# A change to a kernel

A Trainium2 kernel in raw Bass. Each change is traced through the code before it is run; then its result is given, and at the end why.

## The inputs

From the reference program:

~~~python
kernel_name = 'mk_seq_postln_d1_jaxref_r4_309a5f'
~~~

The reference program's inputs, by name, type and shape:

~~~text
L0_attn_x: float32 [8, 512, 256]
L0_attn_in_proj_w: float32 [512, 256]
L0_attn_in_proj_b: float32 [512]
L0_attn_conv_w: float32 [256, 1, 4]
L0_attn_conv_b: float32 [256]
L0_attn_bc_w: float32 [32, 256]
L0_attn_bc_b: float32 [32]
L0_attn_dt_w: float32 [256, 256]
L0_attn_dt_b: float32 [256]
L0_attn_A_log: float32 [256, 16]
L0_attn_D: float32 [256]
L0_attn_out_w: float32 [256, 256]
L0_attn_out_b: float32 [256]
L0_attn_ln_g: float32 [256]
L0_attn_ln_b: float32 [256]
L0_ffn_router_weight: float32 [8, 256]
L0_ffn_router_bias: float32 [8]
L0_ffn_gate_up_proj: float32 [8, 1024, 256]
L0_ffn_gate_up_proj_bias: float32 [8, 1024]
L0_ffn_down_proj: float32 [8, 256, 512]
L0_ffn_down_proj_bias: float32 [8, 256]
~~~

## The kernel

This version passes the check below. Parts that the changes do not touch are left out, as marked.

~~~python
from contextlib import ExitStack
import numpy as np
import concourse.bass as bass
from concourse import mybir
F32 = mybir.dt.float32
F32R = mybir.dt.float32r
BF16 = mybir.dt.bfloat16
U32 = mybir.dt.uint32
I32 = mybir.dt.int32
ALU = mybir.AluOpType
ACT = mybir.ActivationFunctionType
AX = mybir.AxisListType
P = 128
SEQS, LEN, D = 8, 512, 256
TOKENS = SEQS * LEN
STATE, TAPS = 16, 4
HALVES = D // P
CHPG = P // STATE
GROUPS = D // CHPG
# ... lines 20 to 23 left out
E, TOPK, INNER = 8, 4, 512
ALPHA, LIMIT = 1.702, 7.0
TILE = 512
SUBS = TILE // P
ROW = 272
COL_TOKEN, COL_WEIGHT = D, D + 1
QUEUE = TOKENS + TILE
CH = INNER // P
KD = D // P
W_GU, W_D, W_B = KD * 2 * INNER, CH * D, 2 * CH + D
W_ALL = W_GU + W_D + W_B
class Seq:
    def __init__(self, half, off):
        self.off, self.half = off, half
        self.n = 2 * half + off
        self.p = off % 2
        self.use = half + off // 2
    def at(self, d):
        return Seq(self.half, self.off + d)
class Round:
# ... lines 44 to 58 left out
    def block(self, name):
        before = sum(len(Round(Seq(0, i), i).blocks()) for i in range(Round.FIRST, self.like))
# ... lines 61 to 63 left out
def rounds(eng):
    lo, hi = Round.LOOP.start, Round.LOOP.stop
    for i in range(Round.FIRST, lo):
        yield Round(Seq(0, i), i)
    with eng.Fori(lo // 2, hi // 2) as half:
        for off in range(2):
            yield Round(Seq(half, lo % 2 + off), lo + off)
    for i in range(hi, Round.LAST + 1):
        yield Round(Seq(0, i), i)
# ... lines 73 to 90 left out
TILES = TOKENS * TOPK // TILE + E
PLANNED = TILES + 2
CONSTANTS = constants()
class Steps:
    def __init__(self, eng, sem, use, per):
        self.eng, self.sem, self.base, self.per, self.k = eng, sem, use * per, per, 0
    def then(self, ins):
        self.k += 1
        ins.then_inc(self.sem, 1)
        self.eng.wait_ge(self.sem, self.base + self.k)
    def step(self, ins):
        self.k += 1
        k = self.k
        ins.then_inc(self.sem, 1)
        yield
        self.eng.wait_ge(self.sem, self.base + k)
def weave(*chains):
    chains = list(chains)
    while chains:
        for c in list(chains):
            if next(c, "end") == "end":
                chains.remove(c)
NW = 2 * D + D + D + 2 * STATE
SMALL = (("wr", KD, E), ("gather", 4, 32), ("ident", P), ("lower", E, E), ("upper", E, E), ("slot", TOPK, E),
         ("queue", E), ("spill", SUBS), ("token", TT), ("rate", GROUPS), ("b_in", 4), ("b_conv", HALVES),
         ("b_dt", HALVES), ("skip", HALVES), ("b_bc", 2), ("taps", HALVES, TAPS), ("ln_g", D), ("ln_b", D),
# ... lines 117 to 119 left out
        build(nc, ctx, ins, out)
def build(nc, ctx, ins, out):
    def sem(name):
        return ctx.enter_context(nc.semaphore(name))
    def sb(name, *shape, dt=F32, at=ctx):
        return at.enter_context(nc.sbuf_tensor(name, [P, *shape], dt))
    def part(tensor, at, *shape):
        n = int(np.prod(shape))
        letters = "abc"[:len(shape)]
        text = f"p ({' '.join(letters)}) -> p {' '.join(letters)}"
        return tensor[:, at:at + n].rearrange(text, **dict(zip(letters, shape)))
    def ps(name, cols, at=ctx):
        return at.enter_context(nc.psum_tensor(name, [P, cols], F32))
    queues = nc.dram_tensor("queues", [E * QUEUE + TILE, ROW], F32).ap()
    total = nc.dram_tensor("total", [TOKENS + TILE, D], F32).ap()
    GU = KD * 2 * INNER
    NWE = GU + CH * D
    total_rows = total[0:TOKENS, :].rearrange("(s t p) d -> s p t d", t=TT, p=P)
    out_rows = out.rearrange("s (t p) d -> s p t d", p=P)
    base = sb("base", E)
    small = sb("small", sum(int(np.prod(shape)) for _, *shape in SMALL))
    at, small_parts = 0, {}
    for name, *shape in SMALL:
        small_parts[name] = part(small, at, *shape)
        at += int(np.prod(shape))
    (wr, gather, ident, lower, upper, slot, c_queue, c_spill, token, rate, b_in, b_conv, b_dt, skip, b_bc, tap, ln_g,
     ln_b, b_router) = small_parts.values()
    scrap = sb("scrap", 3)
    neg_half = sb("neg_half", TT)
    expert_i = sb("expert_i", PLANNED, dt=I32)
    row_i = sb("row_i", PLANNED, dt=I32)
    base_i = sb("base_i", E, dt=I32)
    pairs_i = sb("pairs_i", 1, dt=I32)
# ... lines 153 to 158 stand in the diff
    w_hi = sb("w_hi", KD, NW, dt=F32R, at=one)
    w_lo = sb("w_lo", KD, NW, dt=F32R, at=one)
    bc_hi = sb("bc_hi", KD, 2, P, dt=F32R, at=one)
    bc_lo = sb("bc_lo", KD, 2, P, dt=F32R, at=one)
    pick = sb("pick", 8, P, dt=F32R, at=one)
    taps = sb("taps", HALVES * TAPS, P, at=one)
    bo_hi = sb("bo_hi", D, dt=F32R, at=one)
    bo_lo = sb("bo_lo", D, dt=F32R, at=one)
    ones_r = sb("ones_r", P, dt=F32R, at=one)
    before = sb("before", P, dt=BF16, at=one)
    ones = sb("ones", P, dt=BF16, at=one)
    A = KD * LEN
    xt = part(first_raw, 0, KD, LEN)
    xt_hi = part(first_wh, 0, KD, LEN)
    xt_lo = part(first_wh, A, KD, LEN)
    x = sb("x", TT, D, at=one)
    xpad = part(first_raw, 2 * A, HALVES, TAPS - 1 + LEN)
    xc = [sb(f"xc{i}", HALVES, LEN, at=one) for i in range(2)]
    sg = [sb(f"sg{i}", HALVES, LEN, at=one) for i in range(2)]
    xc_hi = part(first_wh, 2 * A, KD, LEN)
    xc_lo = part(first_wl, 0, KD, LEN)
    relu = part(first_raw, A, HALVES, LEN)
    expo = sb("expo", HALVES, LEN, at=one)
    rest = sb("rest", HALVES, LEN, at=one)
    dt_st = [part(first_wl, A, 2 * HALVES, LEN), sb("dt_st1", 2 * HALVES, LEN, dt=F32R, at=one)]
    u_st = [sb(f"u_st{i}", 2 * HALVES, LEN, dt=F32R, at=one) for i in range(2)]
    b_rep = [sb(f"b_rep{i}", LEN, at=one) for i in range(2)]
    c_rep = [sb(f"c_rep{i}", LEN, at=one) for i in range(2)]
    decay = [sb(f"decay{i}", 2, LEN, at=one) for i in range(2)]
    state = [sb(f"state{i}", 2, LEN, at=one) for i in range(4)]
    read = [sb(f"read{i}", 4, LEN, at=one) for i in range(2)]
    y = sb("y", HALVES, LEN, at=one)
    y_hi = sb("y_hi", HALVES, LEN, dt=F32R, at=one)
    y_lo = sb("y_lo", HALVES, LEN, dt=F32R, at=one)
    z = sb("z", TT, D, at=one)
# ... lines 194 to 198 left out
    x1t = sb("x1t", KD, LEN, at=one)
# ... lines 200 to 216 left out
    s_const, s_raw = sem("s_const"), sem("s_raw")
    s_set_dve, s_set_act, s_set_pool = sem("s_set_dve"), sem("s_set_act"), sem("s_set_pool")
    s_xt, s_x = sem("s_xt"), sem("s_x")
    bank_full = [sem(f"bank_full{i}") for i in range(2)]
    bank_read = [sem(f"bank_read{i}") for i in range(2)]
    s_xt_hi, s_xt_lo, s_silu, s_xc_hi, s_xc_lo = (sem(n) for n in ("s_xt_hi", "s_xt_lo", "s_silu", "s_xc_hi", "s_xc_lo"))
    s_exp, s_log, s_rest0, s_rest, s_sum, s_dt, s_u = (sem(n) for n in ("s_exp", "s_log", "s_rest0", "s_rest", "s_sum", "s_dt", "s_u"))
    s_hi, s_lo = sem("s_hi"), sem("s_lo")
    s_pdt, s_pu, s_decay, s_bu, s_state, s_read, s_quad = (sem(n) for n in ("s_pdt", "s_pu", "s_decay", "s_bu", "s_state", "s_read", "s_quad"))
    s_skip, s_y, s_y_hi, s_y_lo = (sem(n) for n in ("s_skip", "s_y", "s_y_hi", "s_y_lo"))
    s_norm, s_rstd, s_normed1, s_scaled, s_x1 = (sem(n) for n in ("s_norm", "s_rstd", "s_normed1", "s_scaled", "s_x1"))
    s_route, s_rexp, s_chosen, s_index = (sem(n) for n in ("s_route", "s_rexp", "s_chosen", "s_index"))
    s_scrap = sem("s_scrap")
    s_left = sem("s_left")
    s_scat = [sem(f"s_scat{i}") for i in range(2)]
    s_total = [sem(f"s_total{i}") for i in range(2)]
    s_stats, s_residual = sem("s_stats"), sem("s_residual")
# ... lines 234 to 237 left out
    c_before, c_ones, b_out = state[0][:, 0, 0:P], state[0][:, 0, P:2 * P], state[0][0:1, 0, 2 * P:2 * P + D]
# ... lines 239 to 241 left out
    def after(eng, s, n):
        if not isinstance(n, int) or n > 0:
            eng.wait_ge(s, n)
# ... lines 245 to 253 left out
    c_tile, past = part(flat(expo[:, :, :]), 0, PLANNED, E), part(flat(expo[:, :, :]), PLANNED * E, 2, PLANNED, E)
# ... lines 255 to 258 left out
    pad = part(read[0][:, :, :].rearrange("p a b -> p (a b)"), 0, SUBS, ROW)
    raw_w, wh, wl, xq = [first_raw], [first_wh], [first_wl], [first_rows]
    s_rows = [sem(f"s_rows{i}") for i in range(2)]
    s_tr, s_tok, s_share = sem("s_tr"), sem("s_tok"), sem("s_share")
    s_ends = sem("s_ends")
    s_tload, s_plan, s_tables, s_pad = sem("s_tload"), sem("s_plan"), sem("s_tables"), sem("s_pad")
    s_w = [sem(f"s_w{i}") for i in range(2)]
    s_wh, s_wl, s_bias = sem("s_wh"), sem("s_wl"), sem("s_bias")
    s_gu, s_down = sem("s_gu"), sem("s_down")
# ... lines 268 to 271 left out
    def plan(dve):
        dve.wait_ge(s_tload, 16)
        steps = Steps(dve, s_plan, 0, 15)
        dve.memset(one_row[:, :], 1.0)
        steps.then(dve.tensor_tensor(used[:, :], base[:, :], c_queue[:, :], ALU.subtract))
        steps.then(dve.tensor_scalar(used_i[:, :], used[:, :], float(TILE - 1), None, ALU.add))
        steps.then(dve.tensor_scalar(used_i[:, :], used_i[:, :], TILE.bit_length() - 1, None, ALU.arith_shift_right))
        steps.then(dve.tensor_copy(tiles_e[:, :], used_i[:, :]))
        steps.then(dve.tensor_tensor_scan(upto[:, :], one_row[:, :], tiles_e[:, :], 0.0, ALU.mult, ALU.add))
        steps.then(dve.tensor_tensor(first[:, :], upto[:, :], tiles_e[:, :], ALU.subtract))
        dve.tensor_scalar(t_valid[:, :], c_tile[:, :, 0], upto[:, E - 1:E], None, ALU.is_lt)
        dve.tensor_scalar(pairs_f[:, :], upto[:, E - 1:E], -1.0, None, ALU.add)
        for i, edge in enumerate((upto, first)):
            last = dve.tensor_tensor(past[:, i, :, :], edge[:, :].unsqueeze(1).broadcast_to([P, PLANNED, E]),
                                     c_tile[:, :, :], ALU.is_le)
        steps.then(last)
        dve.tensor_copy(pairs_i[:, :], pairs_f[:, :])
        dve.tensor_reduce(t_expert[:, :], past[:, 0, :, :], AX.X, ALU.add)
        steps.then(dve.tensor_tensor(past[:, 1, :, :], past[:, 1, :, :],
                                     first[:, :].unsqueeze(1).broadcast_to([P, PLANNED, E]), ALU.mult))
        dve.tensor_scalar(pairs_i[:, :], pairs_i[:, :], 1, None, ALU.arith_shift_right)
        dve.tensor_scalar(t_expert[:, :], t_expert[:, :], float(E - 1), None, ALU.min)
        steps.then(dve.tensor_reduce(t_start[:, :], past[:, 1, :, :], AX.X, ALU.max))
        dve.tensor_copy(expert_i[:, :], t_expert[:, :])
        dve.tensor_scalar(t_expert[:, :], t_expert[:, :], float(QUEUE), float(-E * QUEUE), ALU.mult, ALU.add)
        steps.then(dve.tensor_tensor(t_row[:, :], c_tile[:, :, 0], t_start[:, :], ALU.subtract))
        steps.then(dve.tensor_scalar(t_row[:, :], t_row[:, :], float(TILE), None, ALU.mult))
        steps.then(dve.tensor_tensor(t_row[:, :], t_row[:, :], t_expert[:, :], ALU.add))
        steps.then(dve.tensor_tensor(t_row[:, :], t_row[:, :], t_valid[:, :], ALU.mult))
        steps.then(dve.tensor_scalar(t_row[:, :], t_row[:, :], float(E * QUEUE), None, ALU.add))
        steps.then(dve.tensor_copy(row_i[:, :], t_row[:, :]))
        assert steps.k == steps.per, steps.k
        dve.memset(scrap[:, 0:1], 0.0).then_inc(s_tables, 1)
    def copy_weights(act, t, part):
# ... lines 306 to 331 stand in the diff
        sp.dma_start(queues[E * QUEUE:, :].rearrange("(p a) c -> p a c", a=SUBS), pad[:, :, :]).then_inc(s_pad, 16)
        sp.dma_start(total[TOKENS:, :].rearrange("(p a) d -> p a d", a=SUBS), pad[:, :, 0:D]).then_inc(s_pad, 16)
    def write_ends(sp, some):
        for e in some:
            row = sp.value_load(base_i[0:1, e:e + 1], min_val=e * QUEUE, max_val=e * QUEUE + TOKENS)
            sp.dma_start(queues[bass.ds(row, TILE), :].rearrange("(p a) c -> p a c", a=SUBS), pad[:, :, :]).then_inc(s_pad, 16)
    def pe_stage1(pe):
        pe.wait_ge(s_const, SETUP)
        pe.wait_ge(s_set_dve, 2)
        def block(r, name):
            bank, n = r.block(name)
            after(pe, bank_read[bank], n - 1)
            return p_bank[bank], bank_full[bank]
        def product(out, hi, lo, rhs_hi, rhs_lo, stop=True):
            for k in range(KD):
                for n, (a, b) in enumerate(((hi, rhs_hi), (hi, rhs_lo), (lo, rhs_hi))):
                    mm = pe.matmul(out, a(k), b(k), start=(k == 0 and n == 0),
                                   stop=(k == KD - 1 and n == 2 and stop))
            return mm
        def weight(at, n, part):
            return lambda k: part[:, k, at:at + n]
        def project(r, m):
            bank, done = block(r, f"in{m}")
            if m == 0:
                pe.wait_ge(s_xt_hi, r.s.at(1).n + 1)
                pe.wait_ge(s_xt_lo, r.s.at(1).n + 1)
            at = IN + m * P
            product(bank[:, :], weight(at, P, w_hi), weight(at, P, w_lo),
                    lambda k: xt_hi[:, k, :], lambda k: xt_lo[:, k, :]).then_inc(done, 1)
        def convolve(r, h, some):
            if 0 in some:
                bank, _ = block(r, f"cv{h}")
# ... lines 364 to 366 left out
            for j in some:
                mm = pe.matmul(p_bank[b][:, :], taps[:, TAPS * h + j, :], xpad[:, h, j:j + LEN],
                               start=(j == 0), stop=(j == TAPS - 1))
            if TAPS - 1 in some:
                mm.then_inc(bank_full[b], 1)
# ... lines 372 to 377 left out
        def replicate(s, t):
# ... lines 379 to 383 left out
            for i, c in enumerate(tiles):
                which = j + 4 * (c % 2)
                if i == 0:
                    after(pe, s_bu, SLOTS * s.n + t)
                mm = pe.matmul(p_u[:, i * LEN:(i + 1) * LEN], pick[:, which, :], u_st[s.p][:, q, :],
                               start=True, stop=True)
            mm.then_inc(s_pu, 1)
            for i, c in enumerate(tiles):
                which = j + 4 * (c % 2)
                after(pe, s_decay, GROUPS * s.n + 2 * t + i - 1)
                pe.matmul(p_dt[i][:, :], pick[:, which, :], dt_st[s.p][:, q, :], start=True, stop=True).then_inc(s_pdt, 1)
        def sum_states(s, quad):
            half, j = quad // 4, quad % 4
            pe.wait_ge(s_read, SLOTS * s.n + 2 * quad + 2)
            if j == 0:
                after(pe, s_skip, 2 * s.n + half - 1)
            for c in range(4):
                mm = pe.matmul(p_y[half][32 * c:32 * c + 32, :], gather[:, j, :], read[quad % 2][:, c, :],
                               start=(j == 0), stop=(j == 3))
            mm.then_inc(s_quad, 1)
        def project_out(r, b):
# ... lines 405 to 409 left out
            for i in range(2):
                to = bank[:, i * D:(i + 1) * D]
                at = (2 * b + i) * P
                product(to, lambda k: y_hi[:, k, at:at + P], lambda k: y_lo[:, k, at:at + P],
                        lambda k: w_hi[:, k, OUT:OUT + D], lambda k: w_lo[:, k, OUT:OUT + D], stop=False)
                pe.matmul(to, ones_r[0:1, :], bo_hi[0:1, :], start=False, stop=False)
                mm = pe.matmul(to, ones_r[0:1, :], bo_lo[0:1, :], start=False, stop=True)
            mm.then_inc(done, 1)
        def transpose_rows(r, k):
# ... lines 419 to 421 left out
            for t in range(TT):
                mm = pe.transpose(bank[:, t * P:(t + 1) * P], rows[s.p][:, t, k * P:(k + 1) * P], ident[:, :])
            mm.then_inc(done, 1)
        def route(r):
            bank, done = block(r, "rt")
            for k in range(KD):
                src, n = r.block(f"tr{k}")
                pe.wait_ge(bank_read[src], n)
            for t in range(TT):
                for k in range(KD):
                    mm = pe.matmul(bank[:, t * E:(t + 1) * E], x1t[:, k, t * P:(t + 1) * P], wr[:, k, :],
                                   start=(k == 0), stop=(k == KD - 1))
            mm.then_inc(done, 1)
        def count(r):
            bank, done = block(r, "cnt")
            pe.wait_ge(s_chosen, r.s.at(-2).n + 1)
            pe.matmul(bank[:, 0:(TT + 1) * E], before[:, :], flat(chosen[:, :, :]), start=True, stop=False,
                      skip_group_check=True)
            for t in range(TT):
                n = TT - t
                mm = pe.matmul(bank[:, (t + 1) * E:(TT + 1) * E], ones[:, :],
                               chosen[:, t:t + 1, :].broadcast_to([P, n, E]), start=False, stop=(t == TT - 1),
                               skip_group_check=True)
            mm.then_inc(done, 1)
# ... lines 446 to 483 left out
    def act_stage1(act):
        act.wait_ge(s_const, SETUP)
        act.activation(rate[:, :], rate[:, :], ACT.Exp).then_inc(s_set_act, 1)
        def split_x(s):
            act.wait_ge(s_xt, 16 * (s.n + 1))
            act.activation(flat(xt_hi[:, :, :]), flat(xt[:, :, :]), ACT.Copy).then_inc(s_xt_hi, 1)
        def store_in(r, m):
            s = r.s.at(1)
            bank, done = full(act, r, f"in{m}")
            if m == 2:
                after(act, s_y, s.n - 1)
            to = xpad[:, m, TAPS - 1:TAPS - 1 + LEN] if m < 2 else sg[s.p][:, m - 2, :]
            act.activation(to, bank[:, :], ACT.Identity, bias=b_in[:, m:m + 1]).then_inc(done, 1)
        def store_conv(r, h):
            s = r.s.at(1)
            bank, done = full(act, r, f"cv{h}")
            after(act, s_skip, 2 * (s.n - 1))
# ... lines 501 to 513 left out
        def split_xc(r):
            s = r.s.at(1)
            act.wait_ge(s_silu, 2 * s.n + 1)
            act.activation(flat(xc_hi[:, :, :]), flat(xc[s.p][:, :, :]), ACT.Copy).then_inc(s_xc_hi, 1)
        def store_dt(r, h):
            bank, done = full(act, r, f"dt{h}")
            if h == 0:
                after(act, s_lo, r.s.at(1).n)
# ... lines 522 to 532 left out
        def store_bc(r, i):
            s = r.s.at(1)
            bank, done = full(act, r, ("bb", "cc")[i])
            after(act, s_read, SLOTS * (s.n - 1))
            to = (b_rep, c_rep)[i][s.p]
            act.activation(to[:, :], bank[:, :], ACT.Identity, bias=b_bc[:, i:i + 1]).then_inc(done, 1)
        def split_scan_inputs(r):
# ... lines 540 to 542 left out
            after(act, s_pu, SLOTS * (s.n - 1))
            for st, src in ((dt_st, expo), (u_st, relu)):
                act.activation(st[s.p][0:64, 0::2, :], src[0:64, :, :], ACT.Copy)
                act.activation(st[s.p][64:128, 1::2, :], src[64:128, :, :], ACT.Copy).then_inc(s_hi, 1)
        def decays(s, t):
            quad, half, j, tiles = pair_of(t)
            after(act, s_state, SLOTS * s.n + t - 1)
            for i, c in enumerate(tiles):
# ... lines 551 to 554 left out
        def split_y(r):
            s = r.s.at(-1)
            act.wait_ge(s_y, s.n + 1)
            after(act, s_x1, s.n)
            act.activation(flat(y_hi[:, :, :]), flat(y[:, :, :]), ACT.Copy).then_inc(s_y_hi, 1)
        def load_x(r):
            s = r.s
            after(act, s_residual, s.n - 1)
            act.dma_start(x[:, :, :], ins["x"][bass.ds(s.n, 1), :, :].rearrange("s (t p) d -> (s p) t d", p=P))\
               .then_inc(s_x, 16)
        def start_total(r):
            s = r.s.at(-1)
            act.wait_ge(s_x1, s.n + 1)
            act.dma_start(total_rows[bass.ds(s.n, 1), :, :, :].rearrange("s p t d -> (s p) t d"),
                          rows[s.p][:, :, 0:D]).then_inc(s_total[s.p], 16)
        def apply_norm(s, which, to, done):
            act.wait_ge(s_rstd, 4 * s.n + 2 * which + 2)
            for t in range(TT):
                last = act.activation(to[:, t, 0:D], z[:, t, :], ACT.Identity, bias=neg_mean[:, which, t:t + 1],
                                      scale=rstd[:, which, t:t + 1])
            last.then_inc(done, 1)
        def second_norm(r):
            s = r.s.at(-1)
            after(act, s_left, s.n)
            apply_norm(s, 1, rows[s.p], s_x1)
        def store_x1t(r, k):
            bank, done = full(act, r, f"tr{k}")
            act.wait_ge(s_sum, SEQS if not r.a else r.s.n + 1)
            act.activation(x1t[:, k, :], bank[:, :], ACT.Copy).then_inc(done, 1)
# ... lines 584 to 636 left out
    def dve_setup(dve):
# ... lines 638 to 640 left out
        for i in range(HALVES * TAPS):
            dve.tensor_scalar(taps[:, i, :], ident[:, :], tap[:, i // TAPS, i % TAPS:i % TAPS + 1], None, ALU.mult)
# ... lines 643 to 645 left out
        dve.tensor_tensor(w_lo[:, 0, :], raw_w0, w_hi[:, 0, :].bitcast(F32), ALU.subtract)
        dve.tensor_tensor(w_lo[:, 1, :], raw_w1, w_hi[:, 1, :].bitcast(F32), ALU.subtract).then_inc(s_set_dve, 1)
    def dve_setup_rest(dve):
# ... lines 649 to 658 left out
        for k in range(KD):
            for half, to in ((w_hi, bc_hi), (w_lo, bc_lo)):
                for i in range(2):
                    src = half[:, k, BC + STATE * i:BC + STATE * (i + 1)].bitcast(F32)
                    dve.tensor_copy(to[:, k, i, :].rearrange("p (r n) -> p r n", n=STATE),
# ... lines 664 to 668 left out
        dve.tensor_tensor(bo_lo[0:1, :], b_out, bo_hi[0:1, :].bitcast(F32), ALU.subtract)
# ... lines 670 to 672 left out
        dve.tensor_scalar(rate[:, :], rate[:, :], -1.0, None, ALU.mult).then_inc(s_set_dve, 1)
    def dve_stage1(dve):
# ... lines 675 to 677 left out
        def split_x(s):
            dve.wait_ge(s_xt_hi, s.n + 1)
            after(dve, s_xc_hi, s.n)
            dve.tensor_tensor(flat(xt_lo[:, :, :]), flat(xt[:, :, :]), f32(flat(xt_hi[:, :, :])), ALU.subtract)\
               .then_inc(s_xt_lo, 1)
        def split_xc(r):
            s = r.s.at(1)
            dve.wait_ge(s_xc_hi, s.n + 1)
            dve.tensor_tensor(flat(xc_lo[:, :, :]), flat(xc[s.p][:, :, :]), f32(flat(xc_hi[:, :, :])), ALU.subtract)\
               .then_inc(s_xc_lo, 1)
        def softplus_rest(r):
# ... lines 689 to 694 left out
            dve.tensor_tensor(flat(rest[:, :, :]), flat(expo[:, :, :]), flat(rest[:, :, :]), ALU.subtract)\
               .then_inc(s_rest, 1)
        def scan_inputs(r):
# ... lines 698 to 702 left out
            dve.tensor_tensor(flat(relu[:, :, :]), flat(expo[:, :, :]), flat(xc[s.p][:, :, :]), ALU.mult).then_inc(s_u, 1)
        def split_scan_inputs(r, which):
# ... lines 705 to 707 left out
            dve.tensor_tensor(st[s.p][64:128, 0::2, :], src[0:64, :, :], f32(st[s.p][0:64, 0::2, :]), ALU.subtract)
            last = dve.tensor_tensor(st[s.p][0:64, 1::2, :], src[64:128, :, :], f32(st[s.p][64:128, 1::2, :]),
                                     ALU.subtract)
            if which == 1:
                last.then_inc(s_lo, 1)
        def weigh_inputs(r, t):
# ... lines 714 to 717 left out
            after(dve, s_read, SLOTS * s.n + t - 3)
            u = p_u[:, :].rearrange("p (a b) -> p a b", a=2)
            dve.tensor_tensor(state[t % 4][:, :, :], u, b_rep[s.p][:, :].unsqueeze(1).broadcast_to([P, 2, LEN]), ALU.mult).then_inc(s_bu, 1)
        def scan(s, t):
# ... lines 722 to 724 left out
            dve.tensor_tensor_scan(flat(state[t % 4][:, :, :]), flat(decay[t % 2][:, :, :]),
                                   flat(state[t % 4][:, :, :]), 0.0, ALU.mult, ALU.add).then_inc(s_state, 1)
        def skip_path(s, h):
            dve.wait_ge(s_quad, QUADS * s.n + 4 * h + 4)
            dve.scalar_tensor_tensor(y[:, h, :], xc[s.p][:, h, :], skip[:, h:h + 1], p_y[h][:, :], ALU.mult, ALU.add)\
               .then_inc(s_skip, 1)
        def gate(r):
            s = r.s.at(-1)
            dve.wait_ge(s_skip, 2 * s.n + 2)
            dve.tensor_tensor(flat(y[:, :, :]), flat(y[:, :, :]), flat(sg[s.p][:, :, :]), ALU.mult).then_inc(s_y, 1)
        def split_y(r):
            s = r.s.at(-1)
            dve.wait_ge(s_y_hi, s.n + 1)
            dve.tensor_tensor(flat(y_lo[:, :, :]), flat(y[:, :, :]), f32(flat(y_hi[:, :, :])), ALU.subtract)\
# ... lines 739 to 750 left out
        def moments(s, which):
# ... lines 752 to 758 left out
            yield from steps.step(dve.tensor_scalar(neg_mean[:, which, :], mv[:, which, :, 0], -1.0, None, ALU.mult))
            assert steps.k == steps.per, steps.k
# ... lines 761 to 772 left out
        def rank_experts(r, steps):
# ... lines 774 to 783 left out
            dve.tensor_tensor(cmp[:, 0, :, :, :], cmp[:, 0, :, :, :], lower[:, :, :].unsqueeze(1).broadcast_to([P, TT, E, E]), ALU.mult)
            yield from steps.step(dve.tensor_tensor(cmp[:, 1, :, :, :], cmp[:, 1, :, :, :], upper[:, :, :].unsqueeze(1).broadcast_to([P, TT, E, E]), ALU.mult))
# ... lines 786 to 789 left out
            dve.tensor_tensor(ex[:, :, :], lg[:, :, :], top[:, :].unsqueeze(2).broadcast_to([P, TT, E]), ALU.subtract)\
               .then_inc(s_rexp, 1)
        def weigh_experts(r, steps):
# ... lines 793 to 795 left out
            yield from steps.step(dve.tensor_tensor(ex[:, :, :], ex[:, :, :], chosen[:, 0:TT, :], ALU.mult))
            yield from steps.step(dve.tensor_reduce(den[:, 0, :], ex[:, :, :], AX.X, ALU.add))
            yield from steps.step(dve.reciprocal(den[:, 1, :], den[:, 0, :]))
            dve.tensor_tensor(rows[s.p][:, :, COL_WEIGHT:COL_WEIGHT + E], ex[:, :, :],
                              den[:, 1, :].unsqueeze(2).broadcast_to([P, TT, E]), ALU.mult)
# ... lines 801 to 807 left out
        def places(r, steps):
# ... lines 809 to 811 left out
            yield from steps.step(dve.tensor_tensor(spot[:, :, :, :], spot[:, :, :, :],
                                         place[:, :, :].unsqueeze(2).broadcast_to([P, TT, TOPK, E]), ALU.mult))
# ... lines 814 to 822 left out
        for r in rounds(dve):
            for t in range(SLOTS):
# ... lines 825 to 829 left out
                elif r.c and t == 13:
# ... lines 831 to 848 left out
                if r.d and t == 5:
                    weave(weigh_experts(r, route_steps), places(r, route_steps))
                    assert route_steps.k == ROUTE_STEPS
# ... lines 852 to 871 left out
    def pool_stage1(pool):
        pool.wait_ge(s_set_dve, SET_DVE)
        def read_state(s, t):
# ... lines 875 to 877 left out
            after(pool, s_quad, QUADS * s.n + quad - 1)
            pool.tensor_tensor(read[quad % 2][:, tiles[0]:tiles[0] + 2, :], state[t % 4][:, :, :],
                               c_rep[s.p][:, :].unsqueeze(1).broadcast_to([P, 2, LEN]), ALU.mult).then_inc(s_read, 1)
        def power(s, which):
# ... lines 882 to 884 left out
            pool.tensor_tensor(neg_mean[:, which, :], neg_mean[:, which, :], rstd[:, which, :], ALU.mult)\
                .then_inc(s_rstd, 1)
        def scale(r):
            s = r.s.at(-1)
            pool.wait_ge(s_normed1, s.n + 1)
            pool.tensor_tensor(z[:, :, :], z[:, :, :], ln_g[:, :].unsqueeze(1).broadcast_to([P, TT, D]), ALU.mult)\
                .then_inc(s_scaled, 1)
        def add_offset(r):
            pool.wait_ge(s_stats, 2 * r.s.at(-1).n + 1)
            pool.tensor_tensor(x[:, :, :], x[:, :, :], ln_b[:, :].unsqueeze(1).broadcast_to([P, TT, D]), ALU.add)
        def scatter(s, some):
            if 0 in some:
                pool.wait_ge(s_index, s.n + 1)
                after(pool, s_scrap, s.n)
                pool.tensor_tensor(scrap[:, 1:2], neg_half[:, 0:1], neg_half[:, 0:1], ALU.mult).then_inc(s_scrap, 1)
# ... lines 900 to 904 left out
        def release_rows(r):
            s = r.s.at(-3)
            pool.wait_ge(s_scat[s.p], 16 * TT * TOPK * (s.use + 1))
            pool.wait_ge(s_total[s.p], 16 * (s.use + 1))
            pool.wait_ge(s_left, s.n + 1)
            pool.tensor_tensor(scrap[:, 2:3], neg_half[:, 0:1], neg_half[:, 0:1], ALU.mult).then_inc(s_left, 1)
# ... lines 911 to 917 left out
                    read_state(r.s, t - 1)
                if r.e and t < 7:
                    scatter(r.s.at(-3), range(t + 9, t + 10))
                if r.d and t in SCATTERS_AFTER:
                    scatter(r.s.at(-2), SCATTERS_AFTER[t])
                if r.e and t == 7:
                    release_rows(r)
                if r.c and t == 9:
                    power(r.s.at(-1), 0)
                    add_offset(r)
                if r.c and t == 10:
                    scale(r)
                if r.c and t == 13:
                    power(r.s.at(-1), 1)
            if r.last:
                scatter(r.s.at(-2), range(9, TT * TOPK))
    def sp_stage1(sp):
        def load_sequence(s):
            after(sp, s_xt_lo, s.n)
            sp.dma_start(xt[:, :, :], ins["x_t"][bass.ds(s.n, 1), :, :].rearrange("s (k p) l -> (s p) k l", p=P))\
              .then_inc(s_xt, 16)
        load_sequence(Seq(0, 0))
        for to, src in loads:
            sp.dma_start(to, src).then_inc(s_const, 16)
        load_sequence(Seq(0, 1))
        with sp.Fori(1, SEQS // 2) as half:
            for s in range(2):
                load_sequence(Seq(half, s))
    with nc.Block() as block:
        @block.tensor
        def _(pe):
            pe_stage1(pe)
# ... lines 950 to 956 stand in the diff
            dve_stage1(dve)
            plan(dve)
# ... lines 959 to 965 stand in the diff
            sp.wait_ge(s_lo, SEQS)
            sp.dma_start(c_tile.rearrange("p a b -> p (a b)"), ins["tile"]).then_inc(s_tload, 16)
            sp.wait_ge(s_ends, 2)
            write_spare_rows(sp)
            sp.wait_ge(s_ends, 3)
            write_ends(sp, range(E // 2))
            sp.wait_ge(s_tables, 1)
            load_weights(sp, Seq(0, 0))
            write_ends(sp, range(E // 2, E))
            for i in range(2):
                sp.wait_ge(s_total[i], 16 * (SEQS // 2))
                sp.wait_ge(s_scat[i], 16 * TT * TOPK * (SEQS // 2))
            sp.wait_ge(s_pad, 16 * (E + 2))
            load_rows(sp, Seq(0, 0))
    pone.close()
    one.close()
# ... lines 982 to 989 stand in the diff
    tok = [sb(f"tok{i}", SUBS, dt=U32, at=two) for i in range(2)]
    share = [sb(f"share{i}", SUBS, at=two) for i in range(2)]
    xh = [sb(f"xh{i}", KD, TILE, dt=F32R, at=two) for i in range(2)]
    xl = [sb(f"xl{i}", KD, TILE, dt=F32R, at=two) for i in range(2)]
# ... lines 994 to 1002 stand in the diff
    p_up = [ps(f"p_up{i}", TILE, at=ptwo) for i in range(2)]
# ... lines 1004 to 1010 stand in the diff
    LAG = 2
    def last_pair(eng):
        return eng.value_load(pairs_i[0:1, 0:1], min_val=TOKENS * TOPK // TILE // 2 - 1, max_val=TILES // 2 - 1)
    def tiles(eng, last_p):
        for k in range(2):
            yield Seq(0, k)
        with eng.Fori(1, last_p + 1) as pair:
            for k in range(2):
                yield Seq(pair, k)
    def pe_stage2(pe):
        last_p = last_pair(pe)
        def transpose_tile(t):
            pe.wait_ge(s_rows[t.p], 16 * (t.use + 1))
            after(pe, s_xl, KD * t.n)
            for k in range(KD):
                for a in range(SUBS):
                    mm = pe.transpose(p_x[k][:, a * P:(a + 1) * P], xq[t.p][:, a, k * P:(k + 1) * P], ident[:, :])
                mm.then_inc(s_tr, 1)
        def up_projection(t, i):
# ... lines 1030 to 1036 stand in the diff
                    c = k * 2 * INNER + at
                    for m, (w, v) in enumerate(((wh, xh), (wh, xl), (wl, xh))):
                        mm = pe.matmul(to[:, :], w[t.p][:, c:c + P], v[t.p][:, k, :],
                                       start=(k == 0 and m == 0), stop=(k == KD - 1 and m == 2))
            mm.then_inc(s_gu, 1)
# ... lines 1042 to 1058 stand in the diff
            for i in range(CH):
                up_projection(t, i)
                if i == 0:
                    transpose_tile(t.at(1))
                if i < LAG and (t.off > 0 or not isinstance(t.half, int)):
                    down_projection(t.at(-1), i + CH - LAG)
            for i in range(CH - LAG):
                down_projection(t, i)
        end = Seq(last_p, 1)
        for i in range(LAG):
            down_projection(end, i + CH - LAG)
    def act_stage2(act):
        last_p = last_pair(act)
        def copy_tile(t, k):
            act.wait_ge(s_tr, KD * t.n + k + 1)
            if k == 0:
                after(act, s_gu, CH * (t.n - 1))
            act.activation(xh[t.p][:, k, :], p_x[k][:, :], ACT.Copy).then_inc(s_xh, 1)
        def sigmoid(t, i):
            n = CH * t.n + i
# ... lines 1079 to 1089 stand in the diff
                           ACT.Copy).then_inc(s_share, 1)
        def weigh_output(t):
            act.wait_ge(s_share, t.n + 1)
            for a in range(SUBS):
                if a % 2 == 0:
                    act.wait_ge(s_o, 2 * t.n + a // 2 + 1)
                last = act.activation(o_v[t.p][:, a, :], o_v[t.p][:, a, :], ACT.Copy, scale=share[t.p][:, a:a + 1])
            last.then_inc(s_scaled_o, 1)
        first_tile = Seq(0, 0)
        for k in range(KD):
            copy_tile(first_tile, k)
        for t in tiles(act, last_p):
# ... lines 1102 to 1111 stand in the diff
                if i < 2:
                    copy_weights(act, t.at(1), i)
                if i == 1:
                    for k in range(KD):
# ... lines 1116 to 1125 stand in the diff
        def read_bias(t):
            dve.wait_ge(s_w[t.p], 16 * (t.use + 1))
            dve.tensor_copy(bias[t.p][:, 0, :], raw_w[t.p][:, NWE:NWE + CH])
            dve.tensor_scalar(bias[t.p][:, 1, :], raw_w[t.p][:, NWE + CH:NWE + 2 * CH], 1.0, None, ALU.add)
            dve.tensor_copy(b_down[t.p][:, :], raw_w[t.p][:, NWE + 2 * CH:W_ALL]).then_inc(s_bias, 1)
        def rest_of_tile(t, k):
            dve.wait_ge(s_xh, KD * t.n + k + 1)
            dve.tensor_tensor(xl[t.p][:, k, :], p_x[k][:, :], xh[t.p][:, k, :].bitcast(F32), ALU.subtract)\
               .then_inc(s_xl, 1)
        def read_chunk(t, i):
            n = CH * t.n + i
            dve.wait_ge(s_gu, n + 1)
            if i == 0:
                dve.wait_ge(s_bias, t.n + 1)
            dve.tensor_scalar(gate_v[i % 2][:, :], p_g[i % 2][:, :], bias[t.p][:, 0, i:i + 1], LIMIT, ALU.add, ALU.min)\
# ... lines 1141 to 1150 stand in the diff
            dve.scalar_tensor_tensor(up_v[i % 2][:, :], up_v[i % 2][:, :], 1.0 - LIMIT, gate_v[i % 2][:, :],
                                     ALU.max, ALU.mult).then_inc(s_prod, 1)
        def times_sigmoid(t, i):
# ... lines 1154 to 1160 stand in the diff
            dve.tensor_copy(tok[t.p][:, :], xq[t.p][:, :, COL_TOKEN].bitcast(I32)).then_inc(s_tok, 1)
        def read_output(t):
            for b in range(2):
                if b == 0:
                    dve.wait_ge(s_down, CH * (t.n + 1))
                dve.tensor_tensor(o_v[t.p][:, 2 * b:2 * b + 2, :], p_o[b][:, :].rearrange("p (a d) -> p a d", d=D),
                                  b_down[t.p][:, :].unsqueeze(1).broadcast_to([P, 2, D]), ALU.add).then_inc(s_o, 1)
        for k in range(KD):
            rest_of_tile(Seq(0, 0), k)
        read_bias(Seq(0, 0))
        for t in tiles(dve, last_p):
            later = t.off > 0 or not isinstance(t.half, int)
# ... lines 1173 to 1182 stand in the diff
                times_sigmoid(t, i)
                if i == 1 and later:
                    read_output(t.at(-1))
                if i == 0:
                    copy_tokens(t)
# ... lines 1188 to 1194 stand in the diff
        def add_output(t):
            if t.off != 0 or not isinstance(t.half, int):
                last = t.at(-1)
                pool.wait_ge(s_add[last.p], ADDS * (last.use + 1))
            pool.wait_ge(s_tok, t.n + 1)
            pool.wait_ge(s_scaled_o, t.n + 1)
            after(pool, s_scrap2, t.n)
            pool.tensor_tensor(scrap[:, 1:2], neg_half[:, 0:1], neg_half[:, 0:1], ALU.mult).then_inc(s_scrap2, 1)
# ... lines 1203 to 1221 stand in the diff
        @block.tensor
        def _(pe):
            pe_stage2(pe)
        @block.scalar
        def _(act):
            act_stage2(act)
        @block.vector
        def _(dve):
            dve_stage2(dve)
        @block.gpsimd
        def _(pool):
            pool_stage2(pool)
        @block.sync
        def _(sp):
            last_p = sp_stage2(sp)
            waits = [(s_w[0], 16 * (last_p + 2)), (s_rows[0], 16 * (last_p + 2))]
            waits += [(s_add[i], ADDS * (last_p + 1)) for i in range(2)]
            stage2_ends.extend(waits)
    ptwo.close()
    two.close()
    three = ctx.enter_context(ExitStack())
    sums = [sb(f"sums{i}", TT, D, at=three) for i in range(SEQS)]
    stats3 = sb("stats3", SEQS, TT, 6, at=three)
    mv3 = sb("mv3", SEQS, TT, 2, at=three)
    rstd3 = sb("rstd3", SEQS, TT, at=three)
    neg_mean3 = sb("neg_mean3", SEQS, TT, at=three)
    s_sums = [sem(f"s_sums{i}") for i in range(SEQS)]
    s_stats3, s_mv3, s_eps3, s_pow3, s_rstd3, s_normed, s_store = (
        sem(n) for n in ("s_stats3", "s_mv3", "s_eps3", "s_pow3", "s_rstd3", "s_normed", "s_store"))
    with nc.Block() as block:
        @block.sync
        def _(sp):
            for s_done, n in stage2_ends:
# ... lines 1255 to 1258 left out
        def _(dve):
            for s in range(SEQS + 2):
# ... lines 1261 to 1270 left out
                if s >= 2:
                    dve.wait_ge(s_mv3, s - 1)
                    dve.tensor_scalar(mv3[:, s - 2, :, 1], mv3[:, s - 2, :, 1], EPS, None, ALU.add)
                    dve.tensor_scalar(neg_mean3[:, s - 2, :], mv3[:, s - 2, :, 0], -1.0, None, ALU.mult)\
                       .then_inc(s_eps3, 1)
        @block.gpsimd
        def _(pool):
            for s in range(SEQS):
# ... lines 1279 to 1281 left out
                pool.tensor_tensor(neg_mean3[:, s, :], neg_mean3[:, s, :], rstd3[:, s, :], ALU.mult).then_inc(s_rstd3, 1)
# ... lines 1283 to 1293 left out
def kernel(**inputs):
# ... lines 1295 to 1302 left out
    small = {
        **CONSTANTS,
        "wr": np.ascontiguousarray(i["ffn_router_weight"].T.reshape(KD, P, E).transpose(1, 0, 2)),
# ... lines 1306 to 1309 left out
        "skip": cols(i["D"]),
# ... lines 1311 to 1316 left out
    arrays = {
        "x": x,
        "x_t": np.ascontiguousarray(x.transpose(0, 2, 1)),
        "weights": np.concatenate([i["in_proj_w"].T, i["dt_w"].T, i["out_w"].T, i["bc_w"].T], axis=1).reshape(KD, P, NW),
        "small": np.concatenate([small[name].reshape(P, -1) for name, *_ in SMALL], axis=1),
        "set_up": np.concatenate([CONSTANTS["before"], CONSTANTS["ones"], np.broadcast_to(i["out_b"], (P, D))], axis=1),
        "pick": CONSTANTS["pick"],
        "tile": CONSTANTS["tile"],
        "w_experts": np.concatenate([
            i["ffn_gate_up_proj"].reshape(E, 2 * INNER, KD, P).transpose(0, 3, 2, 1).reshape(E, P, -1),
            i["ffn_down_proj"].reshape(E, D, CH, P).transpose(0, 3, 2, 1).reshape(E, P, -1),
            i["ffn_gate_up_proj_bias"].reshape(E, 2 * CH, P).transpose(0, 2, 1),
            np.broadcast_to(i["ffn_down_proj_bias"][:, None, :], (E, P, D))], axis=2),
# ... lines 1330 to 1333 left out
    out = nc.dram_tensor("out", (SEQS, LEN, D), F32, kind="ExternalOutput").ap()
# ... lines 1335 to 1337 left out
~~~

## The check

Each version is built for the chip and then run in the instruction-level simulator with its race detector on. The run must end, and the outputs must be finite and agree with the reference within bounds. A version can fail by a data race, a semaphore race, a deadlock, NaN or inf, wrong values, a read of memory that it has not written, or a refusal by the build. The simulator fills memory that was never written with NaN and refuses most reads of bytes that still belong to an earlier tile.

## Change 1, to the kernel above

~~~diff
--- before.py
+++ after.py
@@ -153,6 +153,7 @@
     first_raw = sb("first_raw", W_ALL)
     first_wh = sb("first_wh", NWE, dt=F32R)
     first_wl = sb("first_wl", NWE, dt=F32R)
+    assert GU <= NWE
     first_rows = sb("first_rows", SUBS, ROW)
     one = ctx.enter_context(ExitStack())
     IN, DT_, OUT, BC = 0, 2 * D, 3 * D, 4 * D
@@ -306,26 +307,25 @@
         if part == 0:
             act.wait_ge(s_w[t.p], 16 * (t.use + 1))
             after(act, s_gu, CH * (t.n - 1))
-        if part == 2:
-            after(act, s_down, CH * (t.n - 1))
-        at = slice(part * GU // 2, (part + 1) * GU // 2) if part < 2 else slice(GU, NWE)
+        at = slice(part * GU // 2, (part + 1) * GU // 2)
         act.activation(wh[t.p][:, at], raw_w[t.p][:, at], ACT.Copy).then_inc(s_wh, 1)
-    def rest_of_weights(pool, t, part):
-        pool.wait_ge(s_wh, 3 * t.n + 2 + part)
-        at = slice(0, GU) if part == 0 else slice(GU, NWE)
+    def rest_of_weights(pool, t):
+        pool.wait_ge(s_wh, 2 * t.n + 2)
+        at = slice(0, GU)
         pool.tensor_tensor(wl[t.p][:, at], raw_w[t.p][:, at], wh[t.p][:, at].bitcast(F32), ALU.subtract)\
             .then_inc(s_wl, 1)
     def load_weights(sp, t):
         expert = sp.value_load(expert_i[0:1, bass.ds(t.n, 1)], min_val=0, max_val=E - 1)
-        after(sp, s_wl, 2 * (t.n - 1))
+        after(sp, s_down, CH * (t.n - 1))
+        after(sp, s_wl, t.n - 1)
         after(sp, s_bias, t.n - 1)
         sp.dma_start(raw_w[t.p][:, :], ins["w_experts"][bass.ds(expert, 1), :, :].rearrange("e p c -> (e p) c"))\
           .then_inc(s_w[t.p], 16)
     def load_rows(sp, t):
         row = sp.value_load(row_i[0:1, bass.ds(t.n, 1)], min_val=0, max_val=E * QUEUE)
+        after(sp, s_tr, KD * (t.n - 1))
         after(sp, s_tok, t.n - 1)
         after(sp, s_share, t.n - 1)
-        after(sp, s_tr, KD * (t.n - 1))
         sp.dma_start(xq[t.p][:, :, :], queues[bass.ds(row, TILE), :].rearrange("(p a) c -> p a c", a=SUBS))\
           .then_inc(s_rows[t.p], 16)
     def write_spare_rows(sp):
@@ -950,7 +950,7 @@
         @block.scalar
         def _(act):
             act_stage1(act)
-            for i in range(3):
+            for i in range(2):
                 copy_weights(act, Seq(0, 0), i)
         @block.vector
         def _(dve):
@@ -959,7 +959,7 @@
         @block.gpsimd
         def _(pool):
             pool_stage1(pool)
-            rest_of_weights(pool, Seq(0, 0), 0)
+            rest_of_weights(pool, Seq(0, 0))
         @block.sync
         def _(sp):
             sp_stage1(sp)
@@ -982,8 +982,8 @@
     two = ctx.enter_context(ExitStack())
     ptwo = ctx.enter_context(ExitStack())
     raw_w.append(sb("raw_w1", W_ALL, at=two))
-    wh.append(sb("wh1", NWE, dt=F32R, at=two))
-    wl.append(sb("wl1", NWE, dt=F32R, at=two))
+    wh.append(sb("wh1", GU, dt=F32R, at=two))
+    wl.append(sb("wl1", GU, dt=F32R, at=two))
     bias = [sb(f"bias{i}", 2, CH, at=two) for i in range(2)]
     b_down = [sb(f"b_down{i}", D, at=two) for i in range(2)]
     xq.append(sb("xq1", SUBS, ROW, at=two))
@@ -994,9 +994,7 @@
     gate_v = [sb(f"gate_v{i}", TILE, at=two) for i in range(2)]
     up_v = [sb(f"up_v{i}", TILE, at=two) for i in range(2)]
     sig = [sb(f"sig{i}", TILE, at=two) for i in range(2)]
-    a_v = [sb(f"a_v{i}", TILE, at=two) for i in range(2)]
-    ah = sb("ah", CH, TILE, dt=F32R, at=two)
-    al = sb("al", CH, TILE, dt=F32R, at=two)
+    a_v = sb("a_v", CH, TILE, at=two)
     o_v = [sb(f"o_v{i}", SUBS, D, at=two) for i in range(2)]
     p_x = [ps(f"p_x{i}", TILE, at=ptwo) for i in range(KD)]
     p_g = [ps(f"p_g{i}", TILE, at=ptwo) for i in range(2)]
@@ -1004,7 +1002,7 @@
     p_o = [ps(f"p_o{i}", 2 * D, at=ptwo) for i in range(2)]
     s_scrap2 = sem("s_scrap2")
     s_xh, s_xl = sem("s_xh"), sem("s_xl")
-    s_g, s_up, s_prod, s_sig, s_a, s_ah, s_al = (sem(n) for n in ("s_g", "s_up", "s_prod", "s_sig", "s_a", "s_ah", "s_al"))
+    s_g, s_up, s_prod, s_sig, s_a = (sem(n) for n in ("s_g", "s_up", "s_prod", "s_sig", "s_a"))
     s_o, s_scaled_o = sem("s_o"), sem("s_scaled_o")
     s_add = [sem(f"s_add{i}") for i in range(2)]
     ADDS = 16 * SUBS
@@ -1030,7 +1028,7 @@
             n = CH * t.n + i
             if i == 0:
                 pe.wait_ge(s_xl, KD * (t.n + 1))
-                pe.wait_ge(s_wl, 2 * t.n + 1)
+                pe.wait_ge(s_wl, t.n + 1)
             after(pe, s_up, n - 1)
             for to, at in ((p_g[i % 2], i * P), (p_up[i % 2], INNER + i * P)):
                 for k in range(KD):
@@ -1042,17 +1040,14 @@
         def down_projection(t, i):
             n = CH * t.n + i
             if i == 0:
-                pe.wait_ge(s_wl, 2 * t.n + 2)
+                pe.wait_ge(s_w[t.p], 16 * (t.use + 1))
                 after(pe, s_o, 2 * t.n)
-            pe.wait_ge(s_ah, n + 1)
-            pe.wait_ge(s_al, n + 1)
+            pe.wait_ge(s_a, n + 1)
             c = GU + i * D
             for a in range(SUBS):
                 to = p_o[a // 2][:, (a % 2) * D:(a % 2 + 1) * D]
-                for m, (v, w) in enumerate(((ah, wh), (ah, wl), (al, wh))):
-                    mm = pe.matmul(to, v[:, i, a * P:(a + 1) * P], w[t.p][:, c:c + D],
-                                   start=(i == 0 and a % 2 == 0 and m == 0), stop=(i == CH - 1 and m == 2),
-                                   skip_group_check=True)
+                mm = pe.matmul(to, a_v[:, i, a * P:(a + 1) * P], raw_w[t.p][:, c:c + D],
+                               start=(i == 0 and a % 2 == 0), stop=(i == CH - 1), skip_group_check=True)
             mm.then_inc(s_down, 1)
         transpose_tile(Seq(0, 0))
         for t in tiles(pe, last_p):
@@ -1079,11 +1074,6 @@
             act.wait_ge(s_g, n + 1)
             after(act, s_a, n - 1)
             act.activation(sig[i % 2][:, :], gate_v[i % 2][:, :], ACT.Sigmoid, scale=ALPHA).then_inc(s_sig, 1)
-        def copy_product(t, i):
-            n = CH * t.n + i
-            act.wait_ge(s_a, n + 1)
-            after(act, s_down, n - CH + 1)
-            act.activation(ah[:, i, :], a_v[i % 2][:, :], ACT.Copy).then_inc(s_ah, 1)
         def copy_share(t, expert):
             act.wait_ge(s_rows[t.p], 16 * (t.use + 1))
             act.activation(share[t.p][:, :], xq[t.p][:, :, bass.ds(expert + COL_WEIGHT, 1)].rearrange("p a b -> p (a b)"),
@@ -1102,10 +1092,6 @@
             later = t.off > 0 or not isinstance(t.half, int)
             expert = act.value_load(expert_i[0:1, bass.ds(t.n, 1)], min_val=0, max_val=E - 1)
             for i in range(CH):
-                if i > 0:
-                    copy_product(t, i - 1)
-                elif later:
-                    copy_product(t.at(-1), CH - 1)
                 sigmoid(t, i)
                 if i == 0:
                     copy_share(t, expert)
@@ -1116,10 +1102,7 @@
                         copy_tile(t.at(1), k)
                 if i == 2 and later:
                     weigh_output(t.at(-1))
-                if i == 3:
-                    copy_weights(act, t.at(1), 2)
         end = Seq(last_p, 1)
-        copy_product(end, CH - 1)
         weigh_output(end)
     def dve_stage2(dve):
         last_p = last_pair(dve)
@@ -1141,10 +1124,6 @@
                .then_inc(s_g, 1)
             dve.tensor_scalar(up_v[i % 2][:, :], p_up[i % 2][:, :], bias[t.p][:, 1, i:i + 1], LIMIT + 1.0,
                               ALU.add, ALU.min).then_inc(s_up, 1)
-        def rest_of_product(t, i):
-            n = CH * t.n + i
-            dve.wait_ge(s_ah, n + 1)
-            dve.tensor_tensor(al[:, i, :], a_v[i % 2][:, :], ah[:, i, :].bitcast(F32), ALU.subtract).then_inc(s_al, 1)
         def product_of_chunk(t, i):
             n = CH * t.n + i
             dve.wait_ge(s_up, n + 1)
@@ -1154,7 +1133,8 @@
             n = CH * t.n + i
             dve.wait_ge(s_prod, n + 1)
             dve.wait_ge(s_sig, n + 1)
-            dve.tensor_tensor(a_v[i % 2][:, :], up_v[i % 2][:, :], sig[i % 2][:, :], ALU.mult).then_inc(s_a, 1)
+            after(dve, s_down, n - CH + 1)
+            dve.tensor_tensor(a_v[:, i, :], up_v[i % 2][:, :], sig[i % 2][:, :], ALU.mult).then_inc(s_a, 1)
         def copy_tokens(t):
             dve.wait_ge(s_rows[t.p], 16 * (t.use + 1))
             after(dve, s_add[t.p], ADDS * t.use)
@@ -1173,10 +1153,6 @@
             for i in range(CH):
                 read_chunk(t, i)
                 product_of_chunk(t, i)
-                if i > 0:
-                    rest_of_product(t, i - 1)
-                elif later:
-                    rest_of_product(t.at(-1), CH - 1)
                 if i == 2:
                     for k in range(KD):
                         rest_of_tile(t.at(1), k)
@@ -1188,7 +1164,6 @@
                 if i == 3:
                     read_bias(t.at(1))
         end = Seq(last_p, 1)
-        rest_of_product(end, CH - 1)
         read_output(end)
     def pool_stage2(pool):
         last_p = last_pair(pool)
@@ -1203,19 +1178,17 @@
             for a in range(SUBS):
                 pool.indirect_dma_start(total, bass.IndirectOffsetOnAxis(ap=tok[t.p][:, a:a + 1], axis=0),
                                         o_v[t.p][:, a, :], None, compute_op=ALU.add).then_inc(s_add[t.p], 16)
-        rest_of_weights(pool, Seq(0, 0), 1)
         pool.wait_ge(s_pad, 16 * (E + 2))
         for t in tiles(pool, last_p):
-            rest_of_weights(pool, t.at(1), 0)
+            rest_of_weights(pool, t.at(1))
             if t.off > 0 or not isinstance(t.half, int):
                 add_output(t.at(-1))
-            rest_of_weights(pool, t.at(1), 1)
         add_output(Seq(last_p, 1))
     def sp_stage2(sp):
         last_p = last_pair(sp)
         for t in tiles(sp, last_p):
+            load_rows(sp, t.at(1))
             load_weights(sp, t.at(1))
-            load_rows(sp, t.at(1))
         return last_p
     stage2_ends = []
     with nc.Block() as block:
~~~

### Trace

1. The diff in order.
- `assert GU <= NWE`: a build-time check only.
- `copy_weights`: part 2 goes. `rest_of_weights`: a single GU slice; `s_wh` counts 2 per tile and `s_wl` counts 1.
- `load_weights`: gains `after(sp, s_down, CH * (t.n - 1))`, and its `s_wl` count becomes `t.n - 1`. `load_rows`: waits reordered.
- Stage 1 tail: two weight copies on ACT, one subtraction on Pool.
- `wh1`, `wl1` shrink to GU columns; `a_v` becomes one `[CH, TILE]` F32 tensor; `ah`, `al`, `s_ah`, `s_al` go.
- `down_projection`: one F32 product `a_v` x `raw_w`, with waits on `s_w` and `s_a`.
- ACT loses `copy_product`; DVE loses `rest_of_product`; `times_sigmoid` gains an `s_down` wait.
- Pool loses the second subtraction; SP issues `load_rows` before `load_weights`.

2. Sizes and indices. GU = 2*2*512 = 2048 and NWE = 2048 + 4*256 = 3072. `copy_weights` touches 0:1024 and 1024:2048. `up_projection` reads `c:c + P` with c at most 1024 + 512 + 384 = 1920, ending at 2048. `wh1` of 2048 columns is therefore enough. Columns 2048:3072 are now read only from `raw_w`, up to GU + 3*256 + 256 = 3072, inside W_ALL. Space falls, since `ah` and `al` go and `a_v` grows by only 1024 floats per partition.

3. Operand legality. `a_v[:, i, a*P:(a+1)*P]` is F32 [128,128] and `raw_w[...]` is F32 [128,256]. Both have one dtype, both lie in SBUF, and the output is 256 columns of a 512-column bank. F32 matmuls already occur in `route` and `sum_states`. Precision rises compared with the three-term split, so the values do not suffer.

4. Accumulation flags. For i = 0, a = 0, `start` is true and clears the bank's bits; a = 1 in the same bank starts with false, finds its columns clear and overwrites. The Trainium skill's PSUM page allows exactly this for groups on disjoint columns when only the first matmul clears. Chunks i = 1..3 add, and the next tile clears again. The sum over 4 chunks is complete.

5. Does each down product see its data? `a_v[:, i, :]` is written by `times_sigmoid`, which raises `s_a` to n+1; PE waits `s_a >= n + 1`. `raw_w[t.p]` arrives by DMA on `s_w[t.p]`; PE waits `16 * (t.use + 1)` at i = 0, before any chunk. For tile 0 that is 16, for tile 2 it is 32 on the same semaphore. Both match.

6. Is `raw_w` overwritten while PE still reads it? The load of tile T reuses the buffer of T-2. Its wait `s_down >= 4*(T-1)` covers tiles 0..T-2. For T = 2 that is 4: all of tile 0. For T = 1 it is 0 and skipped, as the buffer is new. Pool's reader: `s_wl >= T-1` covers tiles 0..T-2 at one per tile, and Pool itself waited `s_wh >= 2n + 2`, so both ACT copies are done. DVE's bias reads are covered by `s_bias`. All readers are ordered.

7. Is `a_v` overwritten early? For (t,i), `after(dve, s_down, n - CH + 1)`: at n = 4 the wait is 1, meaning down (0,0) finished; at n = 7 it is 4. At n = 0..3 it is at most 0 and skipped. Exact.

8. `s_wl` elsewhere: PE waits `t.n + 1`, one increment per tile. Pool stage 1 supplies 1 for tile 0; its iteration t supplies tile t+1. The wait for `wl` reuse comes through ACT's `s_gu >= CH*(n-1)` before `s_wh`, so an old up projection has ended before Pool writes.

9. Can the new `s_down` wait on SP close a cycle? In tile t, PE runs up(t,0), transpose(t+1), down(t-1,2), up(t,1), down(t-1,3). Loading weights t+1 needs down(t-1,3). Transpose(t+1) needs the rows of t+1. With the weights issued first, this would be circular; the diff issues `load_rows` first. Before it on SP stands `load_weights(t)`, needing down(t-2,3), which PE reaches in tile t-1. `load_rows(t+1)` needs transposes, tokens and shares of tile t-1 only. No cycle there.

10. ACT then blocks in tile t, i = 0, on `copy_weights(t+1, 0)` until the load lands. Does down(t-1,3) need later ACT work? up(t,1) needs `s_up >= 4t`, reads of the previous tile's chunk 3. down(t-1,3) needs `s_a` = 4t, whose sigmoid ran in tile t-1. `transpose(t+1)` needs `s_xl` for tile t, produced in tile t-1. None depends on the blocked ACT. DVE's (t,2) wait on down(t-1,2) and its `rest_of_tile(t+1)` come afterwards, while the only semaphore wait in `read_output(t-1)` itself is for down(t-1,3). down(t,0) needs that output read, which stands at DVE i = 1. Progress holds.

11. Pool: rest(t+1) precedes `add_output(t-1)`. `copy_tokens(t+1)` needs that addition, one tile later. At the end, tile end+1 is loaded and copied, its wait being `s_down >= CH*end`, which is met; `stage2_ends` still counts `last_p + 2` loads of `s_w[0]`.

12. Which ordering left with `rest_of_product`? Its `s_ah` wait also showed DVE that `times_sigmoid(n-2)` was finished before `read_chunk(n)` rewrote `up_v[i % 2]`. Those two are a read followed by a write on one DVE queue, and between them `product_of_chunk(n-1)` waits `s_up >= n`, raised by `read_chunk(n-1)`, which DVE issues after `times_sigmoid(n-2)`. The skill's VectorE page warns about read-after-write without a semaphore; this is write-after-read, with that wait between. The PSUM page states VectorE's queue is strict FIFO, so the increment awaited there shows `times_sigmoid(n-2)` finished too. `gate_v`'s other reader, `sigmoid(n-2)`, was awaited through `s_sig` in `times_sigmoid(n-2)`. `sig[i % 2]` is rewritten after `s_a >= n - 1`, product n-2 done. These close.

13. PSUM: `p_o` is written for tile t after `s_o >= 2*t.n` and read after `s_down >= CH*(t.n+1)`. PE and DVE alternate on the bank.

14. Forecast: no fault survives. The riskiest new access is PE's direct read of `raw_w` against the following load, closed by `after(sp, s_down, CH * (t.n - 1))`, with the swapped SP order keeping it from deadlocking. The version is expected to pass.

Verdict before the run: it passes the check (chance of passing: 88 in 100).

### Result

The version passed the check. It also gave the right result on a Trainium2 chip.

## Why change 1 passed

A near version deadlocked:

~~~text
DeadlockException: Deadlock detected!
simulate(): machine quiescent with 9 timeline(s) still parked — deadlock:
  Core 0: PE waits for SP, SP waits for PE.
  The program has branches, so an instruction said to be still to come may never run.
  Core 0: PE is stuck at I-6141 (EventSemaphore, just before kernel.py:1025): s_rows0 (Sem153) is 16 and must be >= 32. SP I-7227 (DMACopy, kernel.py:329) would add 16, but comes 8 instructions after I-7205, where SP is stuck; 1 more instruction would add to it.
[cut]
~~~

From that version to this one:

~~~diff
--- before.py
+++ after.py
@@ -1188,6 +1188,6 @@
         last_p = last_pair(sp)
         for t in tiles(sp, last_p):
+            load_rows(sp, t.at(1))
             load_weights(sp, t.at(1))
-            load_rows(sp, t.at(1))
         return last_p
     stage2_ends = []
~~~

The riskiest point is the added wait in `load_weights`, `after(sp, s_down, CH * (t.n - 1))`. PE now reads `raw_w` directly in `down_projection`, so SP must hold the reload until the down products of the tile two before, which used the same buffer, finish. The swapped pair `load_rows(sp, t.at(1))` before `load_weights(sp, t.at(1))` keeps that wait from closing a circle.

The near version issues the weights first. In trip t = 1, SP would wait for `s_down` to reach 4*(2-1) = 4. PE in the same trip runs `up_projection(t, 0)`, then `transpose_tile(t.at(1))`, and after that the last two down products of tile 0. At that point `s_down` is 2. The transpose of tile 2 needs `s_rows0` at 16*(1+1) = 32. The message shows exactly that: PE stuck with `s_rows0` at 16, SP's row copy I-7227 coming 8 instructions after I-7205, where SP is stuck. The cut message does not print the semaphore at I-7205, but it has SP waiting for PE: of the waits in `load_weights` PE raises only `s_down`, and the `s_tr` count of 2 in `load_rows` was reached by tile 0's transposes, so I-7205 is the `s_down` wait.

With the rows first, their waits concern tile 0's transposes, tokens and shares, all reached earlier, so PE goes on to raise `s_down` to 4. The message shows the rule: a queue issues nothing past an unmet wait.

The trace in hindsight. The forecast was right. Step 9 decided it: it stated that weights first "would be circular", and the near version's deadlock confirms this on tile 2. Recounted: `s_down` waits 4 for tile 2, `a_v` reuse waits 1 at n = 4 and 4 at n = 7, columns end at 1920 + 128 = 2048, `a_v` grows by 1024 floats. In step 12 the write-after-read on `up_v` is closed by DVE's own `s_up >= n` wait in `product_of_chunk(n-1)`; the simulator pass and the right chip result are consistent with that closing. The result also bears out steps 3 and 4 on F32 operands and accumulation flags for this kernel. No step rested on left-out lines.

To carry over. When a change adds a wait to a load so that a buffer outlives a new direct reader, trace whether the engine raising that semaphore first needs another load queued behind it on the same issuing engine.
